# A change to a kernel

A Trainium2 kernel in Tile for eight cores. Each change is traced through the code before it is run; then its result is given, and at the end why.

## The inputs

From the reference program:

~~~python
kernel_name = 'mk_sandwich_d2_jaxref_r8_3f8e07'
~~~

The reference program's inputs, by name, type and shape, before any split over the cores:

~~~text
L0_attn_x: bfloat16 [1, 2048, 128]
L0_attn_w_qkv: bfloat16 [384, 128]
L0_attn_w_proj: bfloat16 [128, 128]
L0_attn_b_proj: bfloat16 [128]
L0_ffn_gate_w: bfloat16 [8, 128]
L0_ffn_expert_w: bfloat16 [8, 128, 128]
L1_attn_Wq: bfloat16 [128, 128]
L1_attn_bq: bfloat16 [128]
L1_attn_Wk: bfloat16 [128, 128]
L1_attn_bk: bfloat16 [128]
L1_attn_Wv: bfloat16 [128, 128]
L1_attn_bv: bfloat16 [128]
L1_attn_Wo: bfloat16 [128, 128]
L1_attn_bo: bfloat16 [128]
L1_ffn_w_router: bfloat16 [128, 8]
L1_ffn_w_gating: bfloat16 [128, 8]
L1_ffn_w_gate: bfloat16 [8, 128, 512]
L1_ffn_w_up: bfloat16 [8, 128, 512]
L1_ffn_w_down: bfloat16 [8, 512, 128]
~~~

## The kernel

This version passes the check below. Parts that the changes do not touch are left out, as marked.

~~~python
import heapq
import numpy as np
import concourse.bass as bass
import concourse.tile as tile
from concourse import mybir
F32 = mybir.dt.float32
BF16 = mybir.dt.bfloat16
U32 = mybir.dt.uint32
I32 = mybir.dt.int32
ALU = mybir.AluOpType
ACTF = mybir.ActivationFunctionType
AX = mybir.AxisListType
GROUP = [list(range(8))]
EPS = 1e-5
SCALE = 8.0 ** -0.5
L_LO, L_HI = 1e-20, 1e30
CHUNKS = [(0, 128), (128, 64), (192, 64)]
BIG = 1e30
def input_shard_spec():
    return {}
def kernel(tc: tile.TileContext, ins: dict, outs: list) -> None:
    nc = tc.nc
    out = outs[0]
    full = {k: v[tuple(slice(None) for _ in v.shape)] for k, v in ins.items()}
    K(nc, tc, full, out).run()
def width(ap):
    n = 1
    for d in ap.shape[1:]:
        n *= d
    return n
def estimate(eng, op, args, kw):
    out = kw.get("out", args[0] if args else None)
    if out is None or not hasattr(out, "shape"):
        return 0.1
    n = width(out)
    if eng == "tensor":
        if op == "transpose":
            return out.shape[1] / 1200
        if kw["lhsT"].shape[0] <= 64 and kw["rhs"].shape[0] == 64:
            return 0.016 + n / 4000 if n <= 18 else 0.05 + n / 2000
        return 0.01 + n / 2000
    if eng == "scalar":
        return 0.055 + n / 1200
    if eng == "vector":
        if op in ("bn_stats", "tensor_reduce"):
            n = width(args[1])
        return 0.1 + n / 960 if op != "copy16" else 0.1
    if eng == "gpsimd":
        if kw.get("op") == ALU.pow:
            return 0.35 + 0.16 * n
        return 0.18 + n / (1000 if op == "memset" else 500)
    return 0.0
class Engine:
    def __init__(self, eng, name, sched):
        self.eng, self.name, self.sched = eng, name, sched
    def __getattr__(self, op):
        f = getattr(self.eng, op)
        if not callable(f) or op.startswith("remote") or op in ("partition_id", "dma_start"):
            return f
        def call(*args, **kw):
            self.sched.traced(self.name, estimate(self.name, op, args, kw))
            return f(*args, **kw)
        return call
class Core:
    def __init__(self, nc, sched):
        self.nc = nc
        for name in ("tensor", "vector", "scalar", "gpsimd"):
            setattr(self, name, Engine(getattr(nc, name), name, sched))
    def __getattr__(self, k):
        return getattr(self.nc, k)
class Threads:
    def __init__(self):
        self.heap, self.n, self.now, self.cur, self.last = [], 0, 0.0, 0.0, None
        self.low, self.lows, self.highs = False, set(), set()
        self.waits = {}
        self.free = dict.fromkeys(("tensor", "vector", "scalar", "gpsimd"), 0.0)
    def traced(self, eng, cost):
        start = max(self.free[eng], self.cur + (0.15 if self.last not in (None, eng) else 0.0))
        self.cur = self.free[eng] = start + cost
        self.last = eng
    def fork(self):
        self.cur, self.last = self.now, None
    def spawn(self, gen, at=None, low=None):
        self.n += 1
        if low is not None:
            (self.lows if low else self.highs).add(self.n)
        heapq.heappush(self.heap, (self.now if at is None else at, self.n, gen))
    def run(self):
        while self.heap:
            self.now, n, gen = heapq.heappop(self.heap)
            if n in self.lows:
                due = min([t for t, m, _ in self.heap if m in self.highs], default=1e9)
                if due < self.now + 0.3 and self.waits.get(n, 0) < 3:
                    self.waits[n] = self.waits.get(n, 0) + 1
                    heapq.heappush(self.heap, (due + 0.05, n, gen))
                    continue
                self.waits[n] = 0
            assert self.now < 1000
            self.fork()
            self.low = n in self.lows
            _a = self.nc.next_id()
            dt = next(gen, None)
            print('@@', gen.__name__, n, self.now, _a, self.nc.next_id(), ' '.join('%.2f' % v for v in self.free.values()), flush=True)
            if dt is None:
                continue
            if isinstance(dt, At):
                at = max(dt.t, self.now)
            elif dt == 0:
                at = self.now
            elif self.last is None:
                at = self.now + dt
            else:
                at = self.cur + (0.05 if self.last == "scalar" else 0.15)
            heapq.heappush(self.heap, (at, n, gen))
class At:
    def __init__(self, t):
        self.t = t
def drain(g):
    for _ in g:
        pass
class K:
    def __init__(self, nc, tc, ins, out):
        self.threads = Threads()
        self.nc, self.tc, self.ins, self.out = Core(nc, self.threads), tc, ins, out
        self.slots, self.banks, self.busy = [0.0, 0.0], [], 0
        self.exps = [0.0]
    def run(self):
        tc = self.tc
        with (
            tc.sbuf_pool(name="const", bufs=1) as self.cp,
            tc.sbuf_pool(name="work", bufs=2) as self.wp,
            tc.sbuf_pool(name="ptile", bufs=4) as self.pp,
            tc.psum_pool(name="ps_s", bufs=2) as self.ps_s,
            tc.psum_pool(name="ps_o", bufs=2) as self.ps_o,
            tc.psum_pool(name="ps_m", bufs=2) as self.ps_m,
        ):
            self.body()
    def m_tile(self, shape, dt=F32):
        return self.ps_m.tile(shape, dt, name="misc")
    def slot(self, shape, dt=F32):
        th = self.threads
        while True:
            n = sum(t <= th.now for t in self.slots)
            if n > (th.low and self.busy > 0):
                break
            yield At(min([th.now + 0.1] + [t for t in self.slots if t > th.now]))
        self.slots.pop(0)
        return self.m_tile(shape, dt)
    def bank(self):
        th = self.threads
        while True:
            for b in self.banks:
                if b[0] <= th.now:
                    self.banks.remove(b)
                    return b[1], b[1]
            if sum(t <= th.now for t in self.slots) > (th.low and self.busy > 0):
                self.slots.pop(0)
                return self.m_tile([128, 512])[:], None
            yield At(min([th.now + 0.1] + [t for t in self.slots if t > th.now]))
    def rel_bank(self, h):
        if h is None:
            self.rel()
        else:
            self.banks.append((self.threads.cur, h))
            self.banks.sort(key=lambda b: b[0])
    def rel(self):
        self.slots.append(self.threads.cur)
        self.slots.sort()
    def transpose_to(self, dst, src, eng=None):
        nc = self.nc
        n = src.shape[1]
        p = src.shape[0]
        t = self.m_tile([n, p], BF16)
        nc.tensor.transpose(t[:], src, self.ident[:p, :p])
        (eng or nc.vector).tensor_copy(dst, t[:])
    def rsqrt(self, v, name, eps=EPS):
        nc = self.nc
        p, n = v.shape[0], v.shape[1]
        r = self.wp.tile([128, n], F32, name=name)
        if eps is not None:
            ve = self.wp.tile([128, n], F32, name=name + "e")
            nc.gpsimd.tensor_scalar(ve[:p], v, eps, None, op0=ALU.add)
            v = ve[:p]
        nc.gpsimd.tensor_tensor(r[:p], v, self.mhalf[:p, 0:n], op=ALU.pow)
        return r
    def stats(self, src, tag):
        nc = self.nc
        p = src.shape[0]
        st = self.wp.tile([128, 6], F32, name="st" + tag)
        mv = self.wp.tile([128, 2], F32, name="mv" + tag)
        nc.vector.bn_stats(st[:p], src)
        nc.vector.bn_aggr(mv[:p], st[:p])
        return mv
    def col(self, name):
        return self.wp.tile([128, 1], F32, name=name)
    def cov2(self, a, b, tag):
        p = a.shape[0]
        junk = self.wp.tile([128, 128], F32, name="junk")
        c = self.col("cov" + tag)
        self.nc.vector.scalar_tensor_tensor(junk[:p], a, 2.0 / 128, b, op0=ALU.mult, op1=ALU.mult, accum_out=c[:p])
        return c
    def var_sum(self, va, ra, c2, vb, tag):
        nc = self.nc
        p = va.shape[0]
        t, v = self.col("vs" + tag), self.col("vt" + tag)
        nc.vector.tensor_scalar(t[:p], va, ra, c2, op0=ALU.mult, op1=ALU.add)
        nc.vector.tensor_scalar(v[:p], t[:p], ra, vb, op0=ALU.mult, op1=ALU.add)
        return v
    def body(self):
        nc, tc, ins, cp, wp = self.nc, self.tc, self.ins, self.cp, self.wp
        x = ins["L0_attn_x"]
        nc.scalar.preload_act_table_set("exp_and_others")
        xall = cp.tile([128, 16, 128], BF16, name="xall")
        xsrc = x[0].rearrange("(p t) c -> p t c", t=16)
        wqkv0 = cp.tile([128, 3, 128], BF16, name="wqkv0")
# ... lines 216 to 219 left out
        xo = cp.tile([128, 2, 128], BF16, name="xo")
# ... lines 221 to 230 left out
        dm32 = cp.tile([128, 16], F32, name="dm32")
# ... lines 232 to 236 left out
        self.rm32 = cp.tile([128, 8], F32, name="rm32")
        nc.scalar.dma_start(out=self.rm32[:], in_=rtab[bass.ds(pid, 1), :, :])
        ones = cp.tile([128, 512], BF16, name="ones")
# ... lines 240 to 242 left out
        self.ident = cp.tile([128, 128], BF16, name="ident")
        nc.gpsimd.affine_select(out=self.ident[:], in_=ones[:, 0:128], pattern=[[-1, 128]], compare_op=ALU.is_equal,
                                fill=0.0, base=0, channel_multiplier=1)
        self.mhalf = cp.tile([128, 4], F32, name="mhalf")
        nc.vector.memset(self.mhalf[:], -0.5)
        hm8 = cp.tile([128, 16], BF16, name="hm8")
        nc.gpsimd.affine_select(out=hm8[:], in_=ones[:, 0:16], pattern=[[-8, 16]], compare_op=ALU.is_ge,
                                fill=0.0, base=0, channel_multiplier=1)
        nc.gpsimd.affine_select(out=hm8[:], in_=hm8[:], pattern=[[8, 16]], compare_op=ALU.is_ge,
                                fill=0.0, base=7, channel_multiplier=-1)
        nc.gpsimd.tensor_tensor(hm8[:, 0:8], hm8[:, 0:8], hm8[:, 8:16], op=ALU.add)
        hm = cp.tile([128, 8, 128], BF16, name="hmask")
        nc.scalar.copy(hm[:], hm8[:, 0:8].unsqueeze(2).broadcast_to([128, 8, 128]))
        self.hmask = hm
        def transposed(src, name, act=False):
            n = src.shape[0]
            t = yield from self.slot([128, n], BF16)
            nc.tensor.transpose(t[:], src, self.ident[:n, :n])
            yield 0.45
            d = cp.tile([128, n], BF16, name=name)
            (nc.scalar.copy if act else nc.vector.tensor_copy)(d[:], t[:])
            self.rel()
            self.wt[name] = d
            yield 0.15
        def layer(tag, **kw):
            return dict(tag=tag, kT=cp.tile([128, 2048], BF16, name=f"kT{tag}"),
                        v=cp.tile([128, 16, 16, 9], BF16, name=f"v{tag}"),
                        qm=[cp.tile([128, 8, n], BF16, name=f"qm{tag}{c}") for c, (_, n) in enumerate(CHUNKS)], **kw)
# ... lines 271 to 275 left out
        xoT = cp.tile([128, 2, 128], BF16, name="xoT")
        def own(h, cs):
            xn = wp.tile([128, 128], BF16, name="xn")
# ... lines 279 to 292 left out
        def group(t0, n, early):
            mv = wp.tile([128, 4, 2], F32, name="mvx")
            st = wp.tile([128, 4, 6], F32, name="stx")
# ... lines 296 to 301 left out
            xh = wp.tile([128, 4, 128], BF16, name="xh")
# ... lines 303 to 310 left out
            xT = wp.tile([128, 4, 128], BF16, name="xT")
            (nc.scalar.copy if early else nc.vector.tensor_copy)(xT[:, 0:n], tp[:])
            self.rel()
            yield 0.08 * n + (0.2 if early else 0.4)
            yield from self.make_kv(L0, xT[:, 0:n].rearrange("p a b -> p (a b)"), [xT[:, i, :] for i in range(n)],
                                    t0, early)
        def load_w(name, shape, src, eng=None):
            t = cp.tile(shape, BF16, name=name)
            (eng or nc.sync).dma_start(out=t[:], in_=src)
            return t
        xoc = [xo[:, 0, :]]
        for c in (1, 2):
            t = cp.tile([64, 128], BF16, name=f"xo{c}")
# ... lines 324 to 333 left out
        for k in "qk":
            t = cp.tile([128, 1], BF16, name="bcol" + k)
# ... lines 336 to 338 left out
        wrg = cp.tile([128, 2, 8], BF16, name="wrg")
# ... lines 340 to 345 left out
        def proj(src, name):
            while name not in self.perm:
                yield 0.3
            perm = self.perm[name]
            yield from transposed(src, name)
            r = {1: [self.wt[name]], 2: []}
            for a in range(2):
                d = cp.tile([64, 128], BF16, name=f"{name}h{a}")
# ... lines 354 to 362 left out
        def fills():
            self.rl = cp.tile([128, 6, 16], F32, name="rl")
            nc.gpsimd.memset(self.rl[:], 1.0)
            self.neg = cp.tile([128, 2], F32, name="neg")
            nc.gpsimd.memset(self.neg[:, 0:1], -1.0)
            nc.gpsimd.memset(self.neg[:, 1:2], -10.0)
            self.ident32 = cp.tile([128, 128], F32, name="ident32")
            nc.gpsimd.tensor_copy(self.ident32[:], self.ident[:])
            yield 1.0
            iota8 = cp.tile([128, 8], F32, name="iota8")
            nc.gpsimd.iota(iota8[:], pattern=[[1, 8]], base=0, channel_multiplier=0,
                           allow_small_or_imprecise_dtypes=True)
            self.iota8 = iota8
            self.pz = {}
            for n in (128, 64):
                for j in range(n // 16):
                    t = cp.tile([128, 16, n], BF16, name=f"pz{n}_{j}")
                    if j:
                        nc.gpsimd.memset(t[:, :, 0:16 * j], 0.0)
                        yield 0.4 * j
                    self.pz[n, j] = t
            nc.gpsimd.memset(L1["v"][:, :, :, 8:9], 1.0)
            yield 1.5
            self.dmask = cp.tile([128, 16], BF16, name="dmask")
            nc.gpsimd.tensor_copy(self.dmask[:], dm32[:])
            for k in "qk":
                t32 = cp.tile([128, 1], F32, name="bcol32" + k)
                nc.gpsimd.tensor_copy(t32[:], bcol[k][:])
                L1[k + "b"] = t32
            for k, src in (("wpT", wp0), ("woT", w1["o"])):
                perm = cp.tile([128, 2, 8, 8], BF16, name="perm" + k)
                nc.gpsimd.tensor_copy(perm[:], src[:].rearrange("o (p a d) -> o a p d", a=2, d=8))
                self.perm[k] = perm
        def prep():
# ... lines 397 to 399 left out
            ewT = cp.tile([128, 8, 128], BF16, name="ewT")
# ... lines 401 to 413 left out
            bps = yield from self.slot([1, 128])
            nc.tensor.matmul(bps[:], lhsT=bv[:], rhs=self.wt["woT"][1][0][:], start=True, stop=True)
            yield 0.4
            bo1 = cp.tile([1, 128], BF16, name="bo1")
# ... lines 418 to 421 left out
        def center(c):
            n = CHUNKS[c][1]
            st = wp.tile([128, 6], F32, name="sto")
            mv = cp.tile([128, 2], F32, name=f"mvo{c}")
            nc.vector.bn_stats(st[:n], xoc[c])
            nc.vector.bn_aggr(mv[:n], st[:n])
            yield 0.6
            xc = cp.tile([128, 128], F32, name=f"xoc{c}")
            nc.vector.tensor_scalar(xc[:n], xoc[c], mv[:n, 0:1], None, op0=ALU.subtract)
            ve = cp.tile([128, 1], F32, name=f"vxe{c}")
            nc.vector.tensor_scalar(ve[:n], mv[:n, 1:2], EPS, None, op0=ALU.add)
            self.xoc[c], self.vxe[c], self.mx[c] = xc, ve, mv[:n, 0:1]
            yield 0.4
        def chain(*gens):
            for g in gens:
                yield from g
        self.every = [cp.tile([128, 8, n], BF16, name=f"every{c}") for c, (_, n) in enumerate(CHUNKS)]
        self.x2 = [None] * 3
        E = mybir.EngineType
        with tc.manual_schedule(engines={E.PE, E.Activation, E.DVE, E.Pool}):
            th = self.threads; th.nc = nc
            th.spawn(chain(transposed(wqkv0[:, 1, :], "wkT0", True), transposed(wqkv0[:, 0, :], "wqT0", True),
                           transposed(wqkv0[:, 2, :], "wvT0", act=True)), 2.9)
            th.spawn(own(0, [0]), 3.7)
            for (t0, n), at in zip(groups, (2.4, 5.0, 8.5, 14.0, 20.0)):
                th.spawn(group(t0, n, t0 == 0), at)
            th.spawn(chain(own(1, [1, 2]), center(0), center(1), center(2)), 24.0)
            th.spawn(fills(), 6.0)
            th.spawn(prep(), 25.0)
            th.spawn(self.stream(), 5.0)
            th.run()
            rv = self.flag_value()
        with tc.If(rv > 0, preferred_fallthrough_block=False):
            self.safe()
    def safe(self):
        L0, L1 = self.L0, self.L1
        self.threads.now, self.slots = float("inf"), [0.0, 0.0]
        self.banks, self.threads.low = [], False
        self.causal_bias()
        for c in range(3):
            keys = [(k, None) for k in range(16)]
            drain(self.att(L0, c, keys, shift=self.true_max(L0, c, keys)))
            drain(self.mid(c))
        for c in range(3):
            drain(self.att(L1, c, self.keys1(c), shift=self.true_max(L1, c, self.keys1(c))))
            drain(self.tail(c))
    def keys1(self, c):
        t0, n = CHUNKS[c]
        return [(k, None) for k in range(t0 // 16)] + [(t0 // 16 + j, j) for j in range(n // 16)]
    def causal_bias(self):
        nc, cp = self.nc, self.cp
        st = cp.tile([128, 8, 8, 16], BF16, name="cb")
        eq = cp.tile([128, 8, 8, 16], BF16, name="cbe")
        nc.gpsimd.memset(st[:], 0.0)
        nc.gpsimd.affine_select(out=st[:], in_=st[:], pattern=[[-16, 8], [0, 8], [-1, 16]], compare_op=ALU.is_ge,
                                fill=-BIG, base=0, channel_multiplier=1)
        nc.gpsimd.memset(eq[:], 1.0)
        nc.gpsimd.affine_select(out=eq[:], in_=eq[:], pattern=[[-16, 8], [0, 8], [-1, 16]], compare_op=ALU.is_equal,
                                fill=0.0, base=0, channel_multiplier=1)
        for j in range(8):
            nc.vector.tensor_tensor(eq[:, j], eq[:, j], self.rm32[:].unsqueeze(2).broadcast_to([128, 8, 16]),
                                    op=ALU.mult)
            nc.vector.tensor_tensor(st[:, j], st[:, j], eq[:, j], op=ALU.add)
        self.cb = st
    def true_max(self, L, c, keys):
        nc, wp = self.nc, self.wp
        n = CHUNKS[c][1]
        nm = wp.tile([128, 16], F32, name="tm")
        nc.vector.memset(nm[:n], -BIG)
        for i in range(0, len(keys), 4):
            part = keys[i:i + 4]
            k0 = part[0][0]
            for h in range(16):
                p = slice(64 * (h // 8), 64 * (h // 8) + 64)
                s = self.m_tile([128, 4, 128])
                nc.tensor.matmul(s[:n].rearrange("p b k -> p (b k)"), lhsT=L["qm"][c][p, h % 8, :],
                                 rhs=L["kT"][p, 128 * k0:128 * k0 + 512], start=True, stop=True)
                src = s[:n]
                if part[0][1] is not None:
                    j0 = part[0][1]
                    sb = self.cp.tile([128, 4, 128], F32, name="tmb")
                    nc.vector.tensor_tensor(sb[:n], s[:n], self.cb[:n, j0:j0 + 4].rearrange("p j r i -> p j (r i)"),
                                            op=ALU.add)
                    src = sb[:n]
                m1 = wp.tile([128, 1], F32, name="tm1")
                nc.vector.tensor_reduce(m1[:n], src, axis=AX.XY, op=ALU.max)
                nc.vector.tensor_tensor(nm[:n, h:h + 1], nm[:n, h:h + 1], m1[:n], op=ALU.max)
        nb = wp.tile([128, 16], BF16, name="tmn")
        nc.vector.tensor_scalar(nb[:n], nm[:n], -1.0, None, op0=ALU.mult)
        t = self.m_tile([16, n], BF16)
        nc.tensor.transpose(t[:], nb[:n], self.ident[:n, :n])
        mT = wp.tile([16, n], BF16, name=f"tmT{n}")
        nc.vector.tensor_copy(mT[:], t[:])
        row = self.cp.tile([1, 16, n], BF16, name=f"tmrow{n}")
# ... lines 516 to 518 left out
    def make_q(self, L, xT, c, pool=False):
        nc = self.nc
        n = CHUNKS[c][1]
        q = yield from self.slot([128, n])
        nc.tensor.matmul(q[:], lhsT=self.wt[L["wqT"]][:], rhs=xT, start=True, stop=True)
        yield 0.4
        qs = self.wp.tile([128, n], BF16, name=f"qs{n}")
        if L["qb"] is None:
            nc.vector.tensor_copy(qs[:], q[:])
        else:
            nc.vector.tensor_scalar(qs[:], q[:], L["qb"][:], None, op0=ALU.add)
        self.rel()
        if pool:
            yield 0.4
        (nc.gpsimd if pool else nc.vector).tensor_tensor(
            L["qm"][c][:], self.hmask[:, :, 0:n], qs[:].unsqueeze(1).broadcast_to([128, 8, n]), op=ALU.mult)
        self.ready["q", L["tag"], c] = self.threads.cur + 0.1
    def make_kv(self, L, kmov, vst, k0, early=False):
        nc = self.nc
        n = len(vst)
        k = yield from self.slot([128, 128 * n])
        nc.tensor.matmul(k[:], lhsT=self.wt[L["wkT"]][:], rhs=kmov, start=True, stop=True)
        yield 0.25 + 0.1 * n
        dst = L["kT"][:, 128 * k0:128 * (k0 + n)]
        if L["kb"] is None:
            (nc.scalar.copy if early else nc.vector.tensor_copy)(dst, k[:])
        else:
            nc.vector.tensor_scalar(dst, k[:], L["kb"][:], None, op0=ALU.add)
        self.rel()
        tk = self.threads.cur + 0.1
        yield 0
        v = yield from self.slot([128, n, 128])
        for i in range(n):
            nc.tensor.matmul(v[:, i, :], lhsT=vst[i], rhs=self.wt[L["wvT"]][:], start=True, stop=True)
        for b in range(n):
            self.ready["k", L["tag"], k0 + b] = tk
        yield 0.26 * n + 0.2
        self.rel()
        (nc.scalar.copy if early else nc.vector.tensor_copy)(L["v"][:, k0:k0 + n, :, 0:8], v[:].rearrange("p a (h d) -> p a h d", d=8))
    def kv_from(self, L, c):
        nc = self.nc
        t0, n = CHUNKS[c]
        J = n // 16
        eb = self.cp.tile([128, J, 8, 16], BF16, name=f"eb{n}")
# ... lines 563 to 570 left out
    def stream(self):
        L0, L1 = self.L0, self.L1
        full0 = [(k, None) for k in range(16)]
        pend = []
        for L, c in ((L0, 0), (L0, 1), (L0, 2), (L1, 0), (L1, 1), (L1, 2)):
            yield from self.att(L, c, full0 if L is L0 else self.keys1(c), pend)
        while pend:
            pend.pop(0)()
            yield 0
        for i in (-2, -1):
            t = self.ps_s.tile([128, 2, 512], F32, name="s")
            self.banks += [(self.exps[i], t[:, b, :]) for b in range(2)]
    def att(self, L, c, keys, pend=None, shift=None):
        nc = self.nc
        n = CHUNKS[c][1]
        qm = L["qm"][c]
        q = 128 // n
# ... lines 588 to 594 left out
        def pv(m, pt, kb, u):
            def go():
                if not box:
                    box.extend(self.ps_o.tile([128, 512], F32, name="o")[:, 0:144].rearrange(
# ... lines 599 to 616 left out
        mask, th = None, self.threads
        for m, (kb, j, u) in enumerate(units):
# ... lines 619 to 623 left out
            s = self.ps_s.tile([128, 2, 512], F32, name="s")
# ... lines 625 to 640 left out
            if j is None:
                pt = self.pp.tile([128, 1024], BF16, name="pt")
# ... lines 643 to 648 left out
                def mask(pt=pt, c0=c0):
                    dg = pt[:, :, :, c0:c0 + 16]
                    nc.vector.tensor_tensor(
                        dg, dg, self.dmask[:].unsqueeze(1).unsqueeze(1).broadcast_to([128, 2, hb, 16]), op=ALU.mult)
# ... lines 653 to 663 left out
    def attn_out(self, c, wname, brow, layer, box):
        nc, wp = self.nc, self.wp
        n = CHUNKS[c][1]
        o = self.o
        tag = f"{layer}"
        q = 128 // n
        H = 16 // q
        rl = self.rl[:, 3 * layer + c, 0:H]
        os = wp.tile([128, H, 9 * q], F32, name=f"os{n}" + tag)
        nc.vector.tensor_copy(os[:], o[0])
        nc.vector.tensor_tensor(os[:], os[:], o[1], op=ALU.add)
        on = wp.tile([128, H, 8], BF16, name=f"on{n}" + tag)
        for b in range(q):
            r = slice(b * n, b * n + n)
            nc.vector.reciprocal(rl[r], os[r, :, 9 * b + 8])
        for b in range(q):
            r = slice(b * n, b * n + n)
            nc.vector.tensor_tensor(on[r], os[r, :, 9 * b:9 * b + 8], rl[r].unsqueeze(2).broadcast_to([n, H, 8]),
                                    op=ALU.mult)
        if layer and c == 2 and self.threads.now < float("inf"):
            for i in range(2):
                t = self.ps_o.tile([128, 512], F32, name="o")
                self.banks.append((self.threads.cur + 0.1, t[:]))
        yield 1.3
        onT = wp.tile([8 * H, 128], BF16, name=f"onT{n}" + tag)
        t = yield from self.slot([8 * H, 128], BF16)
        nc.tensor.transpose(t[:], on[:].rearrange("p h d -> p (h d)"), self.ident[:])
        yield 0.35
        nc.vector.tensor_copy(onT[:], t[:])
        self.rel()
        yield 0.3
        y = yield from self.slot([n, 128])
        for b in range(q):
            nc.tensor.matmul(y[:], lhsT=onT[:, b * n:b * n + n], rhs=self.wt[wname][q][b][:], start=(b == 0), stop=False)
        nc.tensor.matmul(y[:], lhsT=self.ones[0:1, 0:n], rhs=brow[:], start=False, stop=True)
        box.append(y)
        yield 0.4
    def tp(self, dst, src):
        t = yield from self.slot([src.shape[1], src.shape[0]], BF16)
        self.nc.tensor.transpose(t[:], src, self.ident[:src.shape[0], :src.shape[0]])
        yield 0.35
        self.nc.vector.tensor_copy(dst, t[:])
        self.rel()
        yield 0.25
    def picks(self, wt, n, xT, tag, box):
        nc = self.nc
        xe = self.cp.tile([128, 8, n], BF16, name=f"xe{n}" + tag)
        step = 512 // n
        wbs = []
        for b in range(0, 8, step):
            wb = yield from self.slot([128, step, n])
            for e in range(step):
                nc.tensor.matmul(wb[:, e, :], lhsT=wt[:n, b + e:b + e + 1].broadcast_to([n, 128]),
                                 rhs=self.ident[:n, :n], start=True, stop=True)
            yield 0.6
            nc.vector.tensor_tensor(xe[:, b:b + step, :], wb[:], xT[:].unsqueeze(1).broadcast_to([128, step, n]),
                                    op=ALU.mult)
            self.rel()
        yield 0.7
        box.append(xe)
    def mid(self, c):
        nc, wp, tc = self.nc, self.wp, self.tc
        n = CHUNKS[c][1]
        self.busy += 1
        box = []
        yield from self.attn_out(c, "wpT", self.w["bp0"], 0, box)
        y = box.pop()
        mv = self.stats(y[:], "ma")
        r = self.rsqrt(mv[:n, 1:2], "rsma")
        c2 = self.cov2(y[:], self.xoc[c][:n], "ma")
        yield 1.4
        t = wp.tile([128, 128], F32, name="m_t0")
        nc.vector.tensor_scalar(t[:n], y[:], mv[:n, 0:1], r[:n], op0=ALU.subtract, op1=ALU.mult)
        self.rel()
        xb = wp.tile([128, 128], BF16, name="m_xb")
        nc.vector.tensor_tensor(xb[:n], t[:n], self.xoc[c][:n], op=ALU.add)
        yield 0.6
        xT = wp.tile([128, n], BF16, name=f"m_xT{n}")
        yield from self.tp(xT[:], xb[:n])
        gp = yield from self.slot([n, 8])
        nc.tensor.matmul(gp[:], lhsT=xT[:], rhs=self.wt["gwT"][:], start=True, stop=True)
        yield 0.3
        gs = wp.tile([128, 8], F32, name="gs")
        nc.vector.tensor_copy(gs[:n], gp[:])
        self.rel()
        mx = wp.tile([128, 8], F32, name="mx")
        nc.vector.max(mx[:n], gs[:n])
        ix = wp.tile([128, 8], U32, name="ix")
        nc.vector.max_index(ix[:n], mx[:n], gs[:n])
        ixf = wp.tile([128, 1], F32, name="ixf")
        nc.vector.tensor_copy(ixf[:n], ix[:n, 0:1])
        oh = wp.tile([128, 8], BF16, name="oh")
        nc.vector.tensor_scalar(oh[:n], self.iota8[:n], ixf[:n], None, op0=ALU.is_equal)
        yield 1.0
        xc = wp.tile([128, 128], F32, name="m_xc")
        nc.vector.tensor_tensor(xc[:n], t[:n], self.xoc[c][:n], op=ALU.add)
        v1 = self.var_sum(mv[:n, 1:2], r[:n], c2[:n], self.vxe[c][:n], "m1")
        w1 = self.col("w1")
        nc.vector.tensor_scalar(w1[:n], v1[:n], EPS, None, op0=ALU.mult)
        yield from self.picks(oh, n, xT, "m", box)
        xe = box.pop()
        z = yield from self.slot([n, 128])
        nc.tensor.matmul(z[:], lhsT=xT[:], rhs=self.ident[:], start=True, stop=False)
        for e in range(8):
            nc.tensor.matmul(z[:], lhsT=xe[:, e, :], rhs=self.wt["ewT"][:, e, :], start=False, stop=(e == 7))
        yield 1.0
        mz = self.stats(z[:], "mc")
        rc = self.rsqrt(mz[:n, 1:2], "rsmc", w1[:n])
        c2 = self.cov2(z[:], xc[:n], "mc")
        yield 1.4
        v2 = self.var_sum(mz[:n, 1:2], rc[:n], c2[:n], v1[:n], "m2")
        rd = self.rsqrt(v2[:n], "rsmd", None)
        t2 = wp.tile([128, 128], F32, name="m_t2")
        nc.vector.tensor_scalar(t2[:n], z[:], mz[:n, 0:1], rc[:n], op0=ALU.subtract, op1=ALU.mult)
        self.rel()
        x2 = self.cp.tile([128, 128], F32, name=f"x2{c}")
        nc.vector.tensor_add(x2[:n], t2[:n], xc[:n])
        v2k = self.cp.tile([128, 1], F32, name=f"v2{c}")
        nc.gpsimd.tensor_copy(v2k[:n], v2[:n])
        self.x2[c] = (x2, v2k)
        yield 1.3
        xh3 = wp.tile([128, 128], BF16, name="m_xh3")
        nc.vector.tensor_scalar(xh3[:n], x2[:n], rd[:n], None, op0=ALU.mult)
        yield 0.3
        x3T = wp.tile([128, n], BF16, name=f"x3T{n}")
        yield from self.tp(x3T[:], xh3[:n])
        self.gather(self.every[c], x3T, "R p f -> S p R f")
        at = self.threads.now + 1.7
        yield from self.make_q(self.L1, x3T[:], c)
        yield At(at)
        yield from self.kv_from(self.L1, c)
        self.busy -= 1
    def gather(self, every, mine, pat):
        tc = self.tc
        with tc.collective(replica_groups=GROUP, shared_outs=[every[:]], sems=1) as cc:
            (recv,) = cc.sems
            inc = cc.remote_dma_broadcast_einops(every[:], mine[:], remote_sem=recv, repeat=pat)
            cc.wait_inc(recv, inc, acquire=[every[:]])
    def flag(self):
        nc, cp = self.nc, self.cp
        le = cp.tile([128, 96], F32, name="le")
        good = cp.tile([128, 96], F32, name="good")
        rl = self.rl[:].rearrange("p a b -> p (a b)")
        nc.vector.tensor_scalar(le[:], rl, 1.0 / L_LO, None, op0=ALU.is_le)
        nc.vector.scalar_tensor_tensor(good[:], rl, 1.0 / L_HI, le[:], op0=ALU.is_ge, op1=ALU.mult)
        f = cp.tile([128, 1], F32, name="flag1")
        nc.vector.tensor_reduce(f[:], good[:], axis=AX.X, op=ALU.min)
        self.flag8 = cp.tile([128, 8, 1], F32, name="flag8")
        self.gather(self.flag8, f, "R p f -> S p R f")
    def flag_value(self):
        nc, cp = self.nc, self.cp
        mn = cp.tile([128, 1], F32, name="flagm")
        nc.vector.tensor_reduce(mn[:], self.flag8[:].rearrange("p r f -> p (r f)"), axis=AX.X, op=ALU.min)
        bd = cp.tile([128, 1], BF16, name="flagb")
        nc.vector.tensor_scalar(bd[:], mn[:], 0.5, None, op0=ALU.is_lt)
        cnt = self.m_tile([1, 1])
        nc.tensor.matmul(cnt[:], lhsT=bd[:], rhs=self.ones[:, 0:1], start=True, stop=True)
        fl = cp.tile([1, 1], I32, name="flagi")
        nc.vector.tensor_copy(fl[:], cnt[:])
        return nc.values_load(fl[:], min_val=0, max_val=128)
    def tail(self, c):
        nc, wp, w = self.nc, self.wp, self.w
        n = CHUNKS[c][1]
        end = c == 2
        self.busy += end
        x2, v2 = self.x2[c]
        box = []
        yield from self.attn_out(c, "woT", w["bo1"], 1, box)
        y = box.pop()
        mv = self.stats(y[:], "ta")
        r = self.rsqrt(mv[:n, 1:2], "rsta")
        c2 = self.cov2(y[:], x2[:n], "ta")
        yield 1.4
        v3 = self.var_sum(mv[:n, 1:2], r[:n], c2[:n], v2[:n], "t3")
        rb = self.rsqrt(v3[:n], "rstb", None)
        t = wp.tile([128, 128], F32, name="t_t0")
        nc.vector.tensor_scalar(t[:n], y[:], mv[:n, 0:1], r[:n], op0=ALU.subtract, op1=ALU.mult)
        self.rel()
        x3 = wp.tile([128, 128], F32, name="t_x3")
        nc.vector.tensor_add(x3[:n], t[:n], x2[:n])
        if end:
            self.flag()
        yield 1.3
        xh = wp.tile([128, 128], BF16, name="t_xh")
        nc.vector.tensor_scalar(xh[:n], x3[:n], rb[:n], None, op0=ALU.mult)
        yield 0.3
        xT = wp.tile([128, n], BF16, name=f"t_xT{n}")
        yield from self.tp(xT[:], xh[:n])
        x3m = self.cp.tile([128, 128], F32, name=f"t_x3m{c}")
        nc.gpsimd.tensor_scalar(x3m[:n], x3[:n], self.mx[c], None, op0=ALU.add)
        rp = yield from self.slot([n, 2, 8])
        nc.tensor.matmul(rp[:].rearrange("p a e -> p (a e)"), lhsT=xT[:], rhs=w["wrg"][:], start=True, stop=True)
        st = dict(cw=None, acc=None, left=8, xe=None, done=0)
        nw = 3 if c else 2
        for i in range(nw):
            if self.threads.now < float("inf"):
                self.threads.spawn(self.expert(c, i, range(i, 8, nw), xT, st), self.threads.cur + 0.1, None if c else True)
        yield 0.3
        nm = wp.tile([128, 2], F32, name="nm")
        nc.vector.tensor_reduce(nm[:n], rp[:], axis=AX.X, op=ALU.max)
        nms = wp.tile([128, 2], F32, name="nms")
        nc.vector.tensor_tensor(nms[:n], nm[:n], self.neg[:n], op=ALU.mult)
        yield 0.4
        er = wp.tile([128, 2, 8], F32, name="er")
        ss = wp.tile([128, 2], F32, name="ss")
        for i, sc in ((0, 1.0), (1, 10.0)):
            nc.scalar.activation(er[:n, i, :], rp[:, i, :], ACTF.Exp, bias=nms[:n, i:i + 1], scale=sc,
                                 accum_out=ss[:n, i:i + 1])
        self.rel()
        yield 0.1
        cw = wp.tile([128, 8], F32, name=f"cw{c}")
        cs, sp, den, w3 = self.col("cs"), self.col("sp"), self.col("den"), self.col(f"w3{c}")
        if c:
            cwb = wp.tile([128, 8], BF16, name="cwb")
            nc.vector.tensor_tensor(cwb[:n], er[:n, 0, :], er[:n, 1, :], op=ALU.mult)
        nc.vector.scalar_tensor_tensor(cw[:n], er[:n, 0, :], 1.0, er[:n, 1, :], op0=ALU.mult, op1=ALU.mult,
                                       accum_out=cs[:n])
        nc.vector.tensor_scalar(sp[:n], ss[:n, 0:1], ss[:n, 1:2], 1e-9, op0=ALU.mult, op1=ALU.mult)
        nc.vector.tensor_add(den[:n], cs[:n], sp[:n])
        nc.vector.tensor_scalar(w3[:n], den[:n], den[:n], 4 * EPS, op0=ALU.mult, op1=ALU.mult)
        st["cw"] = cw
        if c:
            yield 0.1
            yield from self.picks(cwb, n, xT, f"t{c}", box)
            st["xe"] = box.pop()
        if self.threads.now == float("inf"):
            for i in range(nw):
                yield from self.expert(c, i, range(i, 8, nw), xT, st)
        while st["left"]:
            yield 0.1
        yield At(st["end"] + 0.1)
        acc = st["acc"]
        if c:
            y32 = wp.tile([128, n], F32, name="y32")
            nc.vector.tensor_copy(y32[:], acc)
            self.rel_bank(st["bank"])
            yield 0.2
            acc, h = yield from self.bank()
            acc = acc[:n, 0:128]
            nc.tensor.transpose(acc, y32[:], self.ident32[:])
            yield 0.2
        ma = self.stats(acc, "tc")
        r = self.rsqrt(ma[:n, 1:2], "rstc", w3[:n])
        yield 1.4
        t2 = wp.tile([128, 128], F32, name="t_t2")
        nc.vector.tensor_scalar(t2[:n], acc, ma[:n, 0:1], r[:n], op0=ALU.subtract, op1=ALU.mult)
        if c:
            self.rel_bank(h)
        fin = wp.tile([n, 128], BF16, name=f"fin{n}")
        nc.vector.tensor_add(fin[:], t2[:n], x3m[:n])
        yield 0.3
        eo = self.cp.tile([n, 8, 128], BF16, name=f"eo{c}")
        self.gather(eo, fin, "R p f -> S p R f")
        ov = self.out[:, :, :][0].rearrange("(i r) ch -> i (r ch)", r=8)
        t0 = CHUNKS[c][0]
        nc.sync.dma_start(out=ov[t0:t0 + n], in_=eo[:].rearrange("p r c -> p (r c)"))
    def expert(self, c, w, mine, xT, st):
        nc, cp, W = self.nc, self.cp, self.w
        n = CHUNKS[c][1]
        per = 256 // n
        tag = f"{c}{w}"
        for e in mine:
            hts = []
            for f0 in range(0, 4, per):
                while c and st["xe"] is None and len(self.banks) < 3:
                    yield 0.2
                gu, h = yield from self.bank()
                gu = gu.rearrange("p (a b) -> p a b", a=2)
                for i in range(per):
                    nc.tensor.matmul(gu[:, 0, n * i:n * i + n], lhsT=W["wg"][:, e, 128 * (f0 + i):128 * (f0 + i) + 128],
                                     rhs=xT[:], start=True, stop=True)
                while c and st["xe"] is None:
                    yield 0.2
                for i in range(per):
                    nc.tensor.matmul(gu[:, 1, n * i:n * i + n], lhsT=W["wu"][:, e, 128 * (f0 + i):128 * (f0 + i) + 128],
                                     rhs=st["xe"][:, e, :] if c else xT[:], start=True, stop=True)
                yield 0.1
                th = cp.tile([128, 256], BF16, name="th" + tag)
                nc.scalar.activation(th[:], gu[:, 0, :], ACTF.Tanh, scale=0.5)
                u = gu[:, 1, :]
                if c:
                    us = cp.tile([128, 256], BF16, name="us" + tag)
                    nc.scalar.copy(us[:], u)
                    u = us[:]
                yield 0.1
                gg = cp.tile([128, 256], BF16, name="gg" + tag)
                nc.vector.scalar_tensor_tensor(gg[:], th[:], 1.0, gu[:, 0, :], op0=ALU.add, op1=ALU.mult)
                hT = cp.tile([128, 256], BF16, name=f"hT{f0}" + tag)
                if c:
                    self.rel_bank(h)
                (nc.gpsimd if c == 1 else nc.vector).tensor_tensor(hT[:], gg[:], u, op=ALU.mult)
                if not c:
                    self.rel_bank(h)
                hts += [hT[:, n * i:n * i + n] for i in range(per)]
                yield 0.1
            if c:
                if st["acc"] is None:
                    st["acc"], st["bank"] = yield from self.bank()
                    st["acc"] = st["acc"][:, 0:n]
                for f in range(4):
                    st["done"] += 1
                    nc.tensor.matmul(st["acc"], lhsT=W["wd"][:, e, f, :], rhs=hts[f], start=(st["done"] == 1),
                                     stop=(st["done"] == 32))
                st["left"] -= 1
                st["end"] = self.threads.cur
                yield 0
                continue
            ye, h = yield from self.bank()
            ye = ye[:n, 0:128]
            for f in range(4):
                nc.tensor.matmul(ye, lhsT=hts[f], rhs=W["wd"][:, e, f, :], start=(f == 0), stop=(f == 3))
            yield 0.1
            while st["cw"] is None:
                yield 0.1
            cw = st["cw"]
            acc = self.wp.tile([128, 128], F32, name=f"t_acc{c}")
            if st["acc"] is None:
                nc.vector.tensor_scalar(acc[:n], ye, cw[:n, e:e + 1], None, op0=ALU.mult)
            else:
                nc.vector.scalar_tensor_tensor(acc[:n], ye, cw[:n, e:e + 1], st["acc"], op0=ALU.mult, op1=ALU.add)
            st["acc"] = acc[:n]
            self.rel_bank(h)
            st["left"] -= 1
            st["end"] = self.threads.cur
~~~

## The check

Each version is built for the chip and then run in the instruction-level simulator with its race detector on. The run must end, and the outputs must be finite and agree with the reference within bounds. A version can fail by a data race, a semaphore race, a deadlock, NaN or inf, wrong values, a read of memory that it has not written, or a refusal by the build. The simulator fills memory that was never written with NaN and refuses most reads of bytes that still belong to an earlier tile. Tile gives a tile its slot at its first write; tiles of one tag take their slots in the order in which the code first writes them, while other ready work may be reordered; a deadlock over slots is found when the kernel is built. The race detector takes semaphore waits and drains, with what follows from them, as order. Queue order serves between TensorE's matmuls and transposes, except in the row-tile case below; on another engine it does not order a compute instruction's write after an earlier compute instruction's read, whatever the distance. It also counts as data races, when nothing orders them, two engines on one PSUM bank and 32-partition quadrant, reads included; two matmuls from different row tiles of one tiling mode into one bank and quadrant; and two Pool instructions in which different Q7 cores both read or both write the same 16 partitions, the cores being counted from each operand's start partition. A wait on an engine's compute instruction covers its earlier compute instructions. Most reads of SBUF or PSUM bytes last written under another tensor's name are refused, padding included.

## Change 1, to the kernel above

~~~diff
--- before.py
+++ after.py
@@ -123,6 +123,7 @@
         self.threads = Threads()
         self.nc, self.tc, self.ins, self.out = Core(nc, self.threads), tc, ins, out
         self.slots, self.banks, self.busy = [0.0, 0.0], [], 0
+        self.silu = 0
         self.exps = [0.0]
     def run(self):
         tc = self.tc
@@ -457,6 +458,7 @@
         L0, L1 = self.L0, self.L1
         self.threads.now, self.slots = float("inf"), [0.0, 0.0]
         self.banks, self.threads.low = [], False
+        self.silu = 0
         self.causal_bias()
         for c in range(3):
             keys = [(k, None) for k in range(16)]
@@ -830,12 +832,12 @@
         box = []
         yield from self.attn_out(c, "woT", w["bo1"], 1, box)
         y = box.pop()
-        mv = self.stats(y[:], "ta")
-        r = self.rsqrt(mv[:n, 1:2], "rsta")
-        c2 = self.cov2(y[:], x2[:n], "ta")
+        mv = self.stats(y[:], f"ta{c}")
+        r = self.rsqrt(mv[:n, 1:2], f"rsta{c}")
+        c2 = self.cov2(y[:], x2[:n], f"ta{c}")
         yield 1.4
-        v3 = self.var_sum(mv[:n, 1:2], r[:n], c2[:n], v2[:n], "t3")
-        rb = self.rsqrt(v3[:n], "rstb", None)
+        v3 = self.var_sum(mv[:n, 1:2], r[:n], c2[:n], v2[:n], f"t3{c}")
+        rb = self.rsqrt(v3[:n], f"rstb{c}", None)
         t = wp.tile([128, 128], F32, name="t_t0")
         nc.vector.tensor_scalar(t[:n], y[:], mv[:n, 0:1], r[:n], op0=ALU.subtract, op1=ALU.mult)
         self.rel()
@@ -857,7 +859,7 @@
         nw = 3 if c else 2
         for i in range(nw):
             if self.threads.now < float("inf"):
-                self.threads.spawn(self.expert(c, i, range(i, 8, nw), xT, st), self.threads.cur + 0.1, None if c else True)
+                self.threads.spawn(self.expert(c, i, range(i, 8, nw), xT, st), self.threads.cur + 0.1, None if end else True)
         yield 0.3
         nm = wp.tile([128, 2], F32, name="nm")
         nc.vector.tensor_reduce(nm[:n], rp[:], axis=AX.X, op=ALU.max)
@@ -869,6 +871,7 @@
         for i, sc in ((0, 1.0), (1, 10.0)):
             nc.scalar.activation(er[:n, i, :], rp[:, i, :], ACTF.Exp, bias=nms[:n, i:i + 1], scale=sc,
                                  accum_out=ss[:n, i:i + 1])
+        self.silu += 1
         self.rel()
         yield 0.1
         cw = wp.tile([128, 8], F32, name=f"cw{c}")
@@ -886,15 +889,17 @@
             yield 0.1
             yield from self.picks(cwb, n, xT, f"t{c}", box)
             st["xe"] = box.pop()
+        st["fin"] = self.finish(c, st, w3, x3m)
         if self.threads.now == float("inf"):
             for i in range(nw):
                 yield from self.expert(c, i, range(i, 8, nw), xT, st)
-        while st["left"]:
-            yield 0.1
-        yield At(st["end"] + 0.1)
+            yield from st["fin"]
+    def finish(self, c, st, w3, x3m):
+        nc, wp = self.nc, self.wp
+        n = CHUNKS[c][1]
         acc = st["acc"]
         if c:
-            y32 = wp.tile([128, n], F32, name="y32")
+            y32 = wp.tile([128, n], F32, name=f"y32{c}")
             nc.vector.tensor_copy(y32[:], acc)
             self.rel_bank(st["bank"])
             yield 0.2
@@ -902,14 +907,14 @@
             acc = acc[:n, 0:128]
             nc.tensor.transpose(acc, y32[:], self.ident32[:])
             yield 0.2
-        ma = self.stats(acc, "tc")
-        r = self.rsqrt(ma[:n, 1:2], "rstc", w3[:n])
+        ma = self.stats(acc, f"tc{c}")
+        r = self.rsqrt(ma[:n, 1:2], f"rstc{c}", w3[:n])
         yield 1.4
-        t2 = wp.tile([128, 128], F32, name="t_t2")
+        t2 = wp.tile([128, 128], F32, name=f"t_t2{c}")
         nc.vector.tensor_scalar(t2[:n], acc, ma[:n, 0:1], r[:n], op0=ALU.subtract, op1=ALU.mult)
         if c:
             self.rel_bank(h)
-        fin = wp.tile([n, 128], BF16, name=f"fin{n}")
+        fin = wp.tile([n, 128], BF16, name=f"fin{c}")
         nc.vector.tensor_add(fin[:], t2[:n], x3m[:n])
         yield 0.3
         eo = self.cp.tile([n, 8, 128], BF16, name=f"eo{c}")
@@ -917,6 +922,9 @@
         ov = self.out[:, :, :][0].rearrange("(i r) ch -> i (r ch)", r=8)
         t0 = CHUNKS[c][0]
         nc.sync.dma_start(out=ov[t0:t0 + n], in_=eo[:].rearrange("p r c -> p (r c)"))
+    def last_expert(self, c, st):
+        if not st["left"] and self.threads.now < float("inf"):
+            self.threads.spawn(st["fin"], self.threads.cur + 0.15, c < 2)
     def expert(self, c, w, mine, xT, st):
         nc, cp, W = self.nc, self.cp, self.w
         n = CHUNKS[c][1]
@@ -939,21 +947,26 @@
                                      rhs=st["xe"][:, e, :] if c else xT[:], start=True, stop=True)
                 yield 0.1
                 th = cp.tile([128, 256], BF16, name="th" + tag)
-                nc.scalar.activation(th[:], gu[:, 0, :], ACTF.Tanh, scale=0.5)
+                silu = self.silu == 3
+                nc.scalar.activation(th[:], gu[:, 0, :], ACTF.Silu if silu else ACTF.Tanh, scale=1.0 if silu else 0.5)
                 u = gu[:, 1, :]
-                if c:
+                if c and not silu:
                     us = cp.tile([128, 256], BF16, name="us" + tag)
                     nc.scalar.copy(us[:], u)
                     u = us[:]
                 yield 0.1
-                gg = cp.tile([128, 256], BF16, name="gg" + tag)
-                nc.vector.scalar_tensor_tensor(gg[:], th[:], 1.0, gu[:, 0, :], op0=ALU.add, op1=ALU.mult)
                 hT = cp.tile([128, 256], BF16, name=f"hT{f0}" + tag)
-                if c:
+                if silu:
+                    nc.vector.scalar_tensor_tensor(hT[:], th[:], 2.0, u, op0=ALU.mult, op1=ALU.mult)
                     self.rel_bank(h)
-                (nc.gpsimd if c == 1 else nc.vector).tensor_tensor(hT[:], gg[:], u, op=ALU.mult)
-                if not c:
-                    self.rel_bank(h)
+                else:
+                    gg = cp.tile([128, 256], BF16, name="gg" + tag)
+                    nc.vector.scalar_tensor_tensor(gg[:], th[:], 1.0, gu[:, 0, :], op0=ALU.add, op1=ALU.mult)
+                    if c:
+                        self.rel_bank(h)
+                    (nc.gpsimd if c == 1 else nc.vector).tensor_tensor(hT[:], gg[:], u, op=ALU.mult)
+                    if not c:
+                        self.rel_bank(h)
                 hts += [hT[:, n * i:n * i + n] for i in range(per)]
                 yield 0.1
             if c:
@@ -965,7 +978,7 @@
                     nc.tensor.matmul(st["acc"], lhsT=W["wd"][:, e, f, :], rhs=hts[f], start=(st["done"] == 1),
                                      stop=(st["done"] == 32))
                 st["left"] -= 1
-                st["end"] = self.threads.cur
+                self.last_expert(c, st)
                 yield 0
                 continue
             ye, h = yield from self.bank()
@@ -984,4 +997,4 @@
             st["acc"] = acc[:n]
             self.rel_bank(h)
             st["left"] -= 1
-            st["end"] = self.threads.cur
+            self.last_expert(c, st)
~~~

### Trace

1. The hunks, in order.
   - `__init__` and `safe` set `self.silu = 0`, a Python counter.
   - In `tail`, the tags of `stats`, `rsqrt`, `cov2` and `var_sum` gain `{c}` (work pool, bufs=2).
   - Experts of c=1 are spawned with low=True; before, only c=0 was.
   - `self.silu += 1` follows the two Exp activations.
   - The end of `tail` becomes a generator `finish(c, st, w3, x3m)`, kept in `st["fin"]`; tags `y32`, `tc`, `rstc`, `t_t2` and `fin` become per c.
   - `last_expert` spawns it when `st["left"]` reaches 0.
   - `expert` uses Silu when `self.silu == 3`: `us` and `gg` are skipped, and one vector instruction writes `hT`.
   - `st["end"]` disappears.

2. Is the arithmetic equal? The old form is (tanh(g/2)+1)·g·u. Since tanh(g/2)+1 = 2·sigmoid(g), that is 2·silu(g)·u. The new form is `th[:], 2.0, u, op0=ALU.mult, op1=ALU.mult` with th = Silu(1.0·g), also 2·silu(g)·u. The factor 2 that `4 * EPS` in `w3` presumes is kept, so experts of one chunk may mix both forms in one accumulator.

3. Are the operands legal? `scalar_tensor_tensor` reads `th` (SBUF bf16) and `u = gu[:, 1, :]` (PSUM fp32) and writes `hT` (SBUF bf16). The Trainium skill's PSUM page allows one PSUM tensor input per vector instruction, and there is exactly one. Both are [128, 256] at partition 0. With silu, c=1's `hT` is written by vector, so GpSimd never sees the PSUM operand. In the other branch with c nonzero, `u` is still `us` in SBUF, since `if c and not silu` uses the same local `silu`. No yield re-evaluates it: it is read once before the activation.

4. Which table set serves Silu? The ScalarE page says that a load is normally placed before every activation that needs one. The counter reaches 3 only after the third tail's Exp pair, and each later expert activation is Silu, so the main path switches once if the sets differ. A Tanh emitted earlier precedes it in the scalar stream. In `safe`, the counter restarts: tails 0 and 1 use Tanh, and tail 2 has silu=3 and uses Silu. Its Exps come before that. The load at the entry of the `If` block is the compiler's per-block placement; no printed line contradicts it.

5. Can `last_expert` run before `st["fin"]` exists? For c=0, an expert passes `while st["cw"] is None` only after `st["cw"] = cw`; with c=0 no yield lies between that and `st["fin"] = ...`. For c=1 or 2, `while c and st["xe"] is None` holds the up-projection, and `st["xe"] = box.pop()` is followed directly by the `fin` line. KeyError is excluded. `self.finish(...)` is a generator, so `acc = st["acc"]` is evaluated at its first step, after the spawn, when the last accumulator is known.

6. Does `finish` read a complete accumulator? c=1: eight experts split as 0,3,6 / 1,4,7 / 2,5; each does four matmuls, `done` runs 1 to 32, `start` at 1 and `stop` at 32. `left` goes 8 to 0, and only the decrement to 0 spawns. All 32 matmuls are traced by then, so the `y32` copy is traced after them and Tile orders the read. c=0: `t_acc0` rotates through two slots; the eighth expert's tile is the one read, and no later one is allocated on the main path.

7. Could the two-slot tags now block? `finish` of different chunks can interleave. `y32{c}`, `sttc{c}`, `mvtc{c}`, `rstc{c}`, `t_t2{c}` and `fin{c}` have one main-path tile each, plus one in `safe`: two slots. `w3{c}` and `cw{c}` already carry c, and `x3m` is `t_x3m{c}` in the constant pool. For `junk`, `nm`, `er` and `t_t0`, no printed hunk makes their lifetimes longer, since `finish` reads none of them.

8. Does low=True for c=1 starve anything? `self.busy += end` in tail 2 is never undone, so low threads then need a free bank or two free slots. `attn_out` for layer 1, c=2 appends two banks, and `stream` appends four at its end. The accumulators of c=1 and c=2 hold at most two bank-like units; each expert's `gu` is released after its product. The c=2 experts hold `gu` before `xe` only past the `len(self.banks) < 3` test. Tail 2 itself raises no need for c=1's banks. `waits` caps each postponement at 3, so low threads move. The loop should drain well before `self.now < 1000`.

9. Can two c=1 experts both see `st["acc"] is None`? The line `st["acc"], st["bank"] = yield from self.bank()` can yield inside `bank`. If expert A waits there and expert B arrives, both get a bank, the later assignment replaces the earlier, and the partial sum in the earlier bank is lost. Low priority makes the wait likelier while `busy` is 1. It needs no free bank and fewer than two free slots at that moment. The expert's own `gu` was given back at a `cur` earlier than its resumption (yield adds 0.15 or 0.05), so a unit is normally free: a bank serves at once, while a slot serves a low thread only if the other is free too. Whether c=1's first accumulation falls into that window depends on the left-out spawn of tails in `att`. This stays a possible fault, not a shown one.

10. `safe`: `self.threads.now` is inf, so `last_expert` spawns nothing and `yield from st["fin"]` runs it in line. `th.low` is False, so `bank` needs only one slot; `slots` was reset to two, the accumulator takes one and `gu` the other, then `rel_bank(h)` returns it. In `finish`, `rel_bank(st["bank"])` precedes the next `bank()`. Closed.

11. Output: `gather(eo, fin, ...)` still waits with `acquire`, and the DMA reads `eo` after it. The traced order of the three gathers may change, but the schedule is the same build on all eight cores. `th.run()` ends only with an empty heap, so all `finish` threads precede `flag_value`.

12. Space: the growth is chiefly two more `t_t2` tags at 1 KiB each, with `y32`, `fin` and small columns, about 4.5 KiB per partition; the full total cannot be formed with lines left out.

13. Weighing: no certain fault. The riskiest new access is `finish`'s copy from `acc`, closed by `if not st["left"]` after the thirty-second matmul. The remaining doubts are the double accumulator of step 9 and Silu's table handling. The forecast is a pass.

Verdict before the run: it passes the check (chance of passing: 70 in 100).

### Result

The version passed the check.

## Why change 1 passed

A near version deadlocked:

~~~text
concourse.bass_interp.DeadlockException: Deadlock detected!
Tile mvtc_6037 (needed by I-6039, InstBNStatsAggregate from kernel.py::62) is waiting for a slot of tag 'mvtc' (without tag= or offset=, a tile's tag is its name) of pool 'work' (bufs=2); all of that tag's slots are held by mvtc_6014, mvtc_6027.
If the tiles on a line above must be live at the same time, raise bufs= for their tag or give some of them another tag.
Core 0, ins I-6042, InstTensorScalarPtr from kernel.py::62 deadlocked waiting for instruction I-6039, InstBNStatsAggregate from kernel.py::62 to complete in instruction I-6042
[cut]
~~~

From that version to this one:

~~~diff
--- before.py
+++ after.py
@@ -833,10 +833,10 @@
         yield from self.attn_out(c, "woT", w["bo1"], 1, box)
         y = box.pop()
-        mv = self.stats(y[:], "ta")
-        r = self.rsqrt(mv[:n, 1:2], "rsta")
-        c2 = self.cov2(y[:], x2[:n], "ta")
+        mv = self.stats(y[:], f"ta{c}")
+        r = self.rsqrt(mv[:n, 1:2], f"rsta{c}")
+        c2 = self.cov2(y[:], x2[:n], f"ta{c}")
         yield 1.4
-        v3 = self.var_sum(mv[:n, 1:2], r[:n], c2[:n], v2[:n], "t3")
-        rb = self.rsqrt(v3[:n], "rstb", None)
+        v3 = self.var_sum(mv[:n, 1:2], r[:n], c2[:n], v2[:n], f"t3{c}")
+        rb = self.rsqrt(v3[:n], f"rstb{c}", None)
         t = wp.tile([128, 128], F32, name="t_t0")
         nc.vector.tensor_scalar(t[:n], y[:], mv[:n, 0:1], r[:n], op0=ALU.subtract, op1=ALU.mult)
@@ -900,5 +900,5 @@
         acc = st["acc"]
         if c:
-            y32 = wp.tile([128, n], F32, name="y32")
+            y32 = wp.tile([128, n], F32, name=f"y32{c}")
             nc.vector.tensor_copy(y32[:], acc)
             self.rel_bank(st["bank"])
@@ -908,12 +908,12 @@
             nc.tensor.transpose(acc, y32[:], self.ident32[:])
             yield 0.2
-        ma = self.stats(acc, "tc")
-        r = self.rsqrt(ma[:n, 1:2], "rstc", w3[:n])
+        ma = self.stats(acc, f"tc{c}")
+        r = self.rsqrt(ma[:n, 1:2], f"rstc{c}", w3[:n])
         yield 1.4
-        t2 = wp.tile([128, 128], F32, name="t_t2")
+        t2 = wp.tile([128, 128], F32, name=f"t_t2{c}")
         nc.vector.tensor_scalar(t2[:n], acc, ma[:n, 0:1], r[:n], op0=ALU.subtract, op1=ALU.mult)
         if c:
             self.rel_bank(h)
-        fin = wp.tile([n, 128], BF16, name=f"fin{n}")
+        fin = wp.tile([n, 128], BF16, name=f"fin{c}")
         nc.vector.tensor_add(fin[:], t2[:n], x3m[:n])
         yield 0.3
~~~

The easiest place to break is three `finish` generators in flight at once. Each writes its mean and variance tile in `self.stats`, then hits `yield 1.4` before `nc.vector.tensor_scalar(t2[:n], acc, ma[:n, 0:1], r[:n], ...)` reads it. Pool `work` has bufs=2. In the near version all three chunks use the name "tc". The message shows mvtc_6014 and mvtc_6027 holding both slots while I-6039 waits to write mvtc_6037. Releasing a slot needs an earlier chunk's `t2` read, which sits, likely, behind I-6039 on the Vector queue, kept in traced order by `manual_schedule`. I-6042 is likely only a victim: the Pool add in `rsqrt` reading mvtc_6037.

`ma = self.stats(acc, f"tc{c}")` gives each chunk its own tag: one tile on the main path and one in `safe`, for two slots. `rstc{c}` and `t_t2{c}` split likewise.

The rule that a tile waits for a slot of its tag comes from the message and the stated slot rule. The kernel before the change also shared "tc"; no printed line barred three tails there. Its traced timing likely kept them apart, perhaps because c=1's experts were not low priority; the lines that spawn the tails are left out.

The trace in hindsight. The forecast was right. Step 7 decided it: it saw that `finish` of different chunks can interleave and counted one main-path tile plus one in `safe` per tag against two slots. One detail there: `y32{c}` exists only for c=1 and c=2, since `if c:` leaves c=0 without one; the count still holds. Step 13 named the accumulator copy as the riskiest access; the near run shows it was the tags. Steps 8 and 9 rested partly on the left-out `att`. The double accumulator of step 9 also stands in the passing version, in unchanged lines; the pass settles only that this schedule's values were right. The space doubt of step 12 and the Silu values are settled for the simulator; the Silu table switch on a chip was not run.

To carry over. When a change turns sequential tails into separately spawned generators, count how many can hold a tile of one tag across a yield against bufs, and check whether the releasing read comes later on the same in-order engine than the next write.
